# A change to a kernel

A Trainium2 kernel in raw Bass. Each change is traced through the code before it is run; then its result is given, and at the end why.

## The inputs

From the reference program:

~~~python
kernel_name = 'mk_decoder_preln_d1_seqx_r4_e3e38f'
~~~

The reference program's inputs, by name, type and shape:

~~~text
x: float32 [8, 112, 512]
ctx_2048: float32 [8, 375, 512]
L0_attn_Wq: float32 [512, 512]
L0_attn_Wkv: float32 [512, 256]
L0_attn_Wo: float32 [512, 512]
L0_attn_bo: float32 [512]
L0_xattn_q_w: float32 [512, 512]
L0_xattn_q_b: float32 [512]
L0_xattn_k_w: float32 [512, 512]
L0_xattn_k_b: float32 [512]
L0_xattn_v_w: float32 [512, 512]
L0_xattn_v_b: float32 [512]
L0_xattn_k_img_w: float32 [512, 512]
L0_xattn_k_img_b: float32 [512]
L0_xattn_v_img_w: float32 [512, 512]
L0_xattn_v_img_b: float32 [512]
L0_xattn_o_w: float32 [512, 512]
L0_xattn_o_b: float32 [512]
L0_xattn_norm_q_w: float32 [512]
L0_xattn_norm_k_w: float32 [512]
L0_xattn_norm_k_img_w: float32 [512]
L0_ffn_Wg: float32 [8, 512, 512]
L0_ffn_Wu: float32 [8, 512, 512]
L0_ffn_Wd: float32 [8, 512, 512]
L0_ffn_Wr: float32 [512, 8]
L0_ffn_temperature: float32 [1]
~~~

## The kernel

This version passes the check below. Parts that the changes do not touch are left out, as marked.

~~~python
from contextlib import ExitStack
import numpy as np
import concourse.bass as bass
from concourse import mybir
F32 = mybir.dt.float32
F32R = mybir.dt.float32r
ALU = mybir.AluOpType
ACT = mybir.ActivationFunctionType
AX = mybir.AxisListType
P = 128
B, S, D = 8, 112, 512
C = D // P
NH, HD = 16, 32
G = 4
R = NH // G
# ... lines 16 to 18 left out
KEYS = IMGP + TXT
TILE = [P, P, KEYS - 2 * P]
CKEYS = 3 * P
# ... lines 22 to 27 left out
NTOK = B * S
# ... lines 29 to 38 left out
def due(value):
    return not isinstance(value, int) or value > 0
# ... lines 41 to 47 left out
        self.start, self.per = self.base + self.n, per
# ... lines 49 to 52 left out
def decoder(nc, x, ctxT, ctx_txt, ctx_last, wkv, wo_attn, bo8, wkT, wkiT, wvT, wviT, wqT, woT, ob, cols,
            wg, wu, wd, wr, out):
    with ExitStack() as ctx:
        base = 16640
        end = 229368
        def at(name, offset, shape, dt=F32):
            size = int(np.prod(shape[1:])) * 4
            assert base + offset + size <= end and offset % 32 == 0, (name, offset, size)
            return nc.alloc_sbuf_tensor_at(name, list(shape), dt, offset=base + offset)
# ... lines 62 to 75 left out
        rm = at("rm", 1920, [S, B])
        meanT = at("meanT", 1952, [P, C, B])
        vT = at("vT", 2080, [P, B])
        vrep = at("vrep", 2112, [P, G, B])
        mcorr = at("mcorr", 2240, [P, B])
        vlast = at("vlast", 2496, [B, D])
        tril = at("tril", 5120, [P, E, E])
        KT0, VV0, QF0 = 5376, 5376 + 48128, 5376 + 48128 + 49152
        KT = at("KT", KT0, [P, C, B, KEYS])
        VV = at("VV", VV0, [P, B, 3, D])
        wk_hi, wk_lo = pair("wk", VV0, [P, C, D])
        txt_raw = [at(f"txt_raw{t}", VV0 + 16384 + 7552 * t, [P, C, TXTN]) for t in range(2)]
        txt_hi, txt_lo = pair("txt", VV0 + 31488, [P, C, TXTN])
        A0 = QF0
        wki_hi, wki_lo = pair("wki", A0, [P, C, D])
        wv_hi, wv_lo = pair("wv", A0 + 16384, [P, C, D])
        wvi_hi, wvi_lo = pair("wvi", A0 + 32768, [P, C, D])
        woA = at("woA", A0 + 32768, [P, G, D])
        wvA = at("wvA", A0 + 40960, [P, C, P])
        rep = at("rep", A0 + 43008, [P, G, R, HD])
        o8 = at("o8", A0 + 45056, [B, D])
        CT0 = A0 + 49152
# ... lines 98 to 103 stand in the diff
        sel = at("sel", CT0 + 16384, [B, B, S])
        QF = at("QF", QF0, [P, C, NTOK])
        X1 = QF0 + 14336
        xt1_hi, xt1_lo = pair("xt1", X1, [P, C, NTOK])
# ... lines 108 to 115 stand in the diff
        nmax, psums, prec = (at(n, 4544 + 128 * i, [S, G, R, 2]) for i, n in enumerate(("nmax", "psums", "prec")))
        nmr = at("nmr", 4928, [S, B])
        wo_raw = at("wo_raw", QF0 + 28672, [P, C, D])
        prob = [at(f"prob{i}", QF0 + 36864 + 6016 * i, [S, R, KEYS]) for i in range(4)]
        wo_hi, wo_lo = pair("wo", QF0 + 60928, [P, C, D])
        ks_hi, ks_lo = zip(*(pair(f"ks{i}", X1 + 66560 + 3008 * i, [P, KEYS]) for i in range(2)))
        vs_hi, vs_lo = zip(*(pair(f"vs{i}", X1 + 72576 + 3072 * i, [P, 3, P]) for i in range(2)))
        xn2 = [at(f"xn2_{i}", KT0 + 43008 + 2048 * i, [S, D]) for i in range(2)]
        X0 = (end - base - 16384) // 32 * 32
        X = at("X", X0, [S, B, D])
        ot_hi, ot_lo = zip(*(pair(f"ot{i}", VV0 + 16384 + 3584 * i, [P, C, S]) for i in range(4)))
        r0 = QF0 + 77312
        zT = at("zT", X1, [E, NTOK])
        wr_hi, wr_lo = pair("wr", r0, [P, C, WRP])
        rank2 = at("rank2", r0 + 2304, [P, NT, E, E])
        z, inh, dist, zone, fb, rnk = (at(n, r0 + 4096 + 224 * i, [P, NT, E])
                                       for i, n in enumerate(("z", "inh", "dist", "zone", "fb", "rnk")))
        s1, s2 = (at(n, r0 + 5440 + 32 * i, [P, NT]) for i, n in enumerate(("s1", "s2")))
        xt_hi, xt_lo = pair("xt", KT0, [P, C, NTOK])
        acc = at("acc", KT0 + 28672, [P, NT, D])
        silu = [at(f"silu{i}", KT0 + 43008 + 2048 * i, [P, 4 * P]) for i in range(2)]
        wtok = at("wtok", KT0 + 47104, [P, NT, E])
        h_hi, h_lo = pair("h", QF0, [P, FC, NTOK])
        e_raw = [at(f"e_raw{i}", QF0 + 28672 + 8192 * i, [P, C, D]) for i in range(3)]
        eu, ed, eg = ([pair(f"{n}{i}", (VV0, QF0 + 53248)[i] + 16384 * k, [P, C, D]) for i in range(2)]
                      for k, n in enumerate(("eu", "ed", "eg")))
        hf = [at(f"hf{i}", QF0 + 102400 + 2048 * i, [P, 4 * P]) for i in range(2)]
        ps = ctx.enter_context(nc.psum_tensor("ps", [P, 8, 512], F32))
        (d_wk, d_x, d_small, d_attn, d_wq, d_ob, d_wo, d_acc, d_wr, d_out, d_vl) = (
            sem(n) for n in ("d_wk", "d_x", "d_small", "d_attn", "d_wq", "d_ob", "d_wo", "d_acc", "d_wr", "d_out", "d_vl"))
        d_txt = [sem(f"d_txt{t}") for t in range(2)]
        d_w = [sem(f"d_w{i}") for i in range(2)]
        d_ctx = [sem(f"d_ctx{i}") for i in range(2)]
# ... lines 149 to 178 left out
        ctx_hi_done = sem("ctx_hi_done")
        ctx_lo_done = sem("ctx_lo_done")
# ... lines 181 to 186 left out
        k_fin = sem("k_fin")
        vl_mm = sem("vl_mm")
        vl_done = sem("vl_done")
        wq_hi_done = sem("wq_hi_done")
        wq_lo_done = sem("wq_lo_done")
# ... lines 192 to 197 left out
        q_sum = sem("q_sum")
        qss_mm = sem("qss_mm")
        qx_done = sem("qx_done")
        qr_done = sem("qr_done")
        q_fin = sem("q_fin")
        ob_done = sem("ob_done")
        qs_zero = sem("qs_zero")
        sk_qhi = sem("sk_qhi")
        sk_hi = sem("sk_hi")
        sk_klo = sem("sk_klo")
        sk_qlo = sem("sk_qlo")
        s_mm = sem("s_mm")
# ... lines 210 to 252 left out
        ds = bass.ds
        def row(t, b):
            return t[:, ds(b, 1), :].rearrange("p a n -> p (a n)")
        def mm3(pe, o, wh, wl, xh, xl, first, last):
            pe.matmul(o, wh, xh, start=first, stop=False)
            pe.matmul(o, wh, xl, start=False, stop=False)
            return pe.matmul(o, wl, xh, start=False, stop=last)
# ... lines 260 to 265 left out
        n_acc = 1 + sum(1 for i in range(1, NTOK) if i % S == 0 or i % P == 0)
        block = ctx.enter_context(nc.Block())
        @block.sync
        def _(sp):
            sp.dma_start(wk_raw[:], wkT).then_inc(d_wk, 16)
            sp.dma_start(txt_raw[0][:], ctx_txt[0]).then_inc(d_txt[0], 16)
            sp.dma_start(X[:], x.rearrange("b q d -> q b d")).then_inc(d_x, 16)
            sp.dma_start(col[:], cols).then_inc(d_small, 16)
            sp.dma_start(wr_raw[:], wr.rearrange("(c p) e -> p c e", p=P)).then_inc(d_wr, 16)
            sp.dma_start(txt_raw[1][:], ctx_txt[1]).then_inc(d_txt[1], 16)
            sp.dma_start(wvA[:], wkv.rearrange("(c p) n -> p c n", p=P)[:, :, P:2 * P]).then_inc(d_attn, 16)
            sp.dma_start(woA[:], wo_attn.rearrange("(g p) n -> p g n", p=P)).then_inc(d_attn, 16)
            sp.dma_start(o8[:], bo8).then_inc(d_attn, 16)
            sp.dma_start(w_slot[0][:], wkiT).then_inc(d_w[0], 16)
            sp.dma_start(w_slot[1][:], wvT).then_inc(d_w[1], 16)
            sp.wait_ge(w_lo_done, 1)
            sp.dma_start(w_slot[0][:], wviT).then_inc(d_w[0], 16)
            sp.wait_ge(wk_lo_done, 1)
            def load_ctx(b, i, par):
                if due(b - 1):
                    sp.wait_ge(ctx_lo_done, b - 1)
                sp.dma_start(ctx_raw[par][:], ctxT[ds(b, 1)].rearrange("a p c n -> (a p) c n")).then_inc(d_ctx[par], 16)
            load_ctx(0, 0, 0)
            load_ctx(1, 0, 1)
# ... lines 290 to 298 stand in the diff
            for b in range(B):
                sp.dma_start(VV[0:1, b, 2, :], vlast[b:b + 1, :]).then_inc(d_vl, 16)
            sp.wait_ge(q_mm, 2 * C)
            sp.dma_start(wo_raw[:], woT).then_inc(d_wo, 16)
            sp.wait_ge(wo_lo_done, 1)
            def load_e(e, i, par):
                for k, w in enumerate((wg, wu, wd)):
                    if due(3 * e + k - 2):
                        sp.wait_ge(e_lo_done, 3 * e + k - 2)
                    if isinstance(e, int) and 3 * e + k == 1:
                        sp.wait_ge(t_mm, 3 * B * G)
                    sp.dma_start(e_raw[k][:], w[ds(e, 1)].rearrange("a (c p) n -> p (a c) n", p=P)).then_inc(d_e[k], 16)
            load_e(0, 0, 0)
            flat = 0
            while flat < NTOK:
                b, s = divmod(flat, S)
                t, p = divmod(flat, P)
                n = min(S - s, P - p)
                if s == 0:
                    sp.wait_ge(x2_done, b + 1)
                sp.dma_start(acc[p:p + n, t, :], X[s:s + n, b, :]).then_inc(d_acc, 16)
                flat += n
            load_e(1, 0, 1)
            pairs(sp, 1, E // 2, load_e)
            for j in range(NT):
                if due(NT * (E - 1) + j + 1):
                    sp.wait_ge(acc_done, NT * (E - 1) + j + 1)
                sp.dma_start(out[j * P:(j + 1) * P, :], acc[:, j, :]).then_inc(d_out, 16)
            sp.wait_ge(d_out, 16 * NT)
        @block.tensor
        def _(pe):
            def ktxt(u):
# ... lines 331 to 333 left out
                if due(u - 3):
# ... lines 335 to 368 left out
            for b in range(B):
                if due(b - 3):
                    pe.wait_ge(x1_done, b - 3)
                pe.matmul(ps[0:S, 4 + b % 4, :], sel[:, b, :], o8[:, :], start=True, stop=True).then_inc(a5_mm, 1)
            def sumsq(b):
                pe.wait_ge(k_sum, b + 1)
                if due(b):
                    pe.wait_ge(kx_done, b)
                pe.matmul(ps[:, 7, 0:KEYS], ones[:, :], ksum[:, :], start=True, stop=True).then_inc(ss_mm, 1)
            def values(b, par, t, last=False):
                if due(3 * b + t - 2):
                    pe.wait_ge(v_evac, 3 * b + t - 2)
                wh, wl = (wv_hi, wv_lo) if t == 2 else (wvi_hi, wvi_lo)
                for k in range(C):
                    mm = mm3(pe, ps[:, 4 + t, :], ctx_hi[par][:, k, t * P:(t + 1) * P],
                             ctx_lo[par][:, k, t * P:(t + 1) * P], wh[:, k, :], wl[:, k, :], k == 0, k == C - 1)
                mm.then_inc(vl_mm if last else v_mm, 1)
            def project(b, i, par, first=False):
                pe.wait_ge(ctx_lo_done, b + 1)
                for c in range(C):
                    pe.wait_ge(k_evac, 5 + 4 * b + c)
                    for k in range(C):
                        mm = mm3(pe, ps[:, c, 0:IMGP], wki_hi[:, k, c * P:(c + 1) * P], wki_lo[:, k, c * P:(c + 1) * P],
                                 ctx_hi[par][:, k, 0:IMGP], ctx_lo[par][:, k, 0:IMGP], k == 0, k == C - 1)
# ... lines 393 to 402 left out
            pe.wait_ge(ctx_lo_done, B + 1)
            values(B, 0, 0, True)
            sumsq(B - 1)
            def transpose_x(b, src, bank, done, free, out_sem):
                pe.wait_ge(done, b + 1)
                if due(b - 1):
# ... lines 409 to 414 left out
            def qsumsq(h):
                pe.wait_ge(q_sum, h + 1)
                pe.wait_ge(q_evac, 4 * h + 1)
                pe.matmul(ps[:, 2 + 2 * h, 0:HALF], ones[:, :], qsum[:, :], start=True, stop=True).then_inc(qss_mm, 1)
            for b in range(B // 2):
                transpose_x(b, xn1, b % 2, xn1_done, xt1_lo_done, x1t_mm)
            pe.wait_ge(wq_lo_done, 1)
            for u in range(2 * C):
                h, c = divmod(u, C)
                bank = 2 + 2 * h + c
                pe.wait_ge(xt1_lo_done, B // 2 * (h + 1))
                if u == 2:
                    pe.wait_ge(v_evac, 3 * B)
                    pe.wait_ge(vl_done, 1)
                if bank == 7:
                    pe.wait_ge(kx_done, B)
                if h == 1 and c < 2:
                    pe.wait_ge(q_evac, 3 + c)
                for k in range(C):
                    mm = mm3(pe, ps[:, bank, 0:HALF], wq_hi[:, k, c * P:(c + 1) * P], wq_lo[:, k, c * P:(c + 1) * P],
                             xt1_hi[:, k, h * HALF:(h + 1) * HALF], xt1_lo[:, k, h * HALF:(h + 1) * HALF],
                             k == 0, k == C - 1)
# ... lines 437 to 445 stand in the diff
                pe.wait_ge(sk_qlo, 4 * n + 4)
                if due(8 * (n - 1) + 4 * a + 4):
                    pe.wait_ge(exp_done, 8 * (n - 1) + 4 * a + 4)
                s = g % 2
                for r in (2 * a, 2 * a + 1):
                    rows, o = slice(HD * r, HD * r + HD), ps[0:S, r, 0:KEYS]
                    pe.matmul(o, qs_hi[s][:, r, :], ks_hi[s][:, :], start=True, stop=False)
                    pe.matmul(o, qs_hi[s][:, r, :], ks_lo[s][:, :], start=False, stop=False)
                    mm = pe.matmul(o, qs_lo[s][rows, :], ks_hi[s][rows, :], start=False, stop=True)
                mm.then_inc(s_mm, 1)
            def turn(n, g, t):
                m = 3 * n + t
                pe.wait_ge(norm_done, 4 * n + 4)
                if due(m - 1):
                    pe.wait_ge(pt_lo_done, m - 1)
                k = TILE[t]
                for r in range(R):
                    mm = pe.transpose(ps[0:k, 4 + (g + t) % 2, r * S:(r + 1) * S], prob[g][:, r, t * P:t * P + k],
                                      ident[0:S, 0:S])
                mm.then_inc(t_mm, 1)
            def pv(n, g, t):
# ... lines 467 to 469 left out
                if due(4 * (n - 1)):
                    pe.wait_ge(diag_done, 4 * (n - 1))
                k, v, p, o = TILE[t], g % 2, t, ps[:, 6 + g % 2, 0:R * S]
                mm = mm3(pe, o, vs_hi[v][0:k, t, :], vs_lo[v][0:k, t, :], pt_hi[p][0:k, :], pt_lo[p][0:k, :],
                         t == 0, t == 2)
                mm.then_inc(pv_mm, 1)
            def project_out(b):
                pe.wait_ge(ot_lo_done, b + 1)
                if due(b - 3):
                    pe.wait_ge(x2_done, b - 3)
                for k in range(C):
                    mm = mm3(pe, ps[0:S, b % 4, :], ot_hi[b % 4][:, k, :], ot_lo[b % 4][:, k, :],
                             wo_hi[:, k, :], wo_lo[:, k, :], k == 0, k == C - 1)
                mm.then_inc(o_mm, 1)
            def attend(b, first=False, last=False):
                for g in range(G):
                    n = 4 * b + g
                    for t in range(3):
                        turn(n, g, t)
                        if t < 2 and not (last and g + 2 >= G):
                            scores(n + 2, (g + 2) % G, t)
                        if not (first and 3 * g + t < 2):
                            back = (t - 2) // 3
                            pv(n + back, (g + back) % G, (t - 2) % 3)
            pe.wait_ge(qx_done, 1)
# ... lines 495 to 500 stand in the diff
            with pe.Fori(1, B - 1) as b:
                attend(b)
            attend(B - 1, last=True)
            pe.wait_ge(wo_lo_done, 1)
            pe.wait_ge(exp_done, 8 * B * G)
            project_out(0)
            pv(B * G - 1, G - 1, 1)
            project_out(1)
            pv(B * G - 1, G - 1, 2)
            def logits(h):
                pe.wait_ge(wr_lo_done, 1)
                pe.wait_ge(xt_lo_done, B // 2 * (h + 1))
                pe.wait_ge(diag_done, 4 * B * G)
                for k in range(C):
                    mm = mm3(pe, ps[0:WRP, 6 + h, 0:HALF], wr_hi[:, k, :], wr_lo[:, k, :],
                             xt_hi[:, k, h * HALF:(h + 1) * HALF], xt_lo[:, k, h * HALF:(h + 1) * HALF], k == 0, k == C - 1)
                mm.then_inc(z_mm, 1)
            for b in range(2, B + 2):
                if b < B:
                    project_out(b)
                if b == B:
# ... lines 522 to 528 left out
            def gate_up(e, par, part, c):
                n = 8 * e + 4 * part + c
                t0, nt = PART[part]
                if due(n - 1):
# ... lines 533 to 538 left out
            def down(e, par, part):
                pe.wait_ge(h_lo_done, 8 * e + 4 * part + 4)
                for j in range(4 * part, (4, NT)[part]):
                    d = NT * e + j
                    if due(d - 1):
# ... lines 544 to 548 left out
            def expert(e, i, par, last=False):
# ... lines 550 to 556 left out
                if not last:
# ... lines 558 to 578 left out
        def _(act):
            own = Count()
            act.preload_act_table_set("natural_log_exp_and_others")
            def hi(o, i):
                return act.activation(o, i, ACT.Copy)
            def root(r, t):
                act.activation(r, t, ACT.Ln).then_inc(act_own, 1)
                act.wait_ge(act_own, own.next())
                return act.activation(r, r, ACT.Exp, scale=-0.5)
            act.wait_ge(d_wk, 16)
            hi(wk_hi[:], wk_raw[:]).then_inc(wk_hi_done, 1)
            act.wait_ge(d_txt[0], 16)
            hi(txt_hi[:], txt_raw[0][:]).then_inc(txt_hi_done, 1)
            def ktxt_out(u):
                t, c = divmod(u, C)
                act.wait_ge(ktxt_mm, u + 1)
                act.activation(KT[:, c, t * TB:(t + 1) * TB, IMGP:KEYS],
                               ps[:, c, 0:TXTN].rearrange("p (b n) -> p b n", b=TB), ACT.Identity,
                               bias=col[:, KB + c:KB + c + 1]).then_inc(k_evac, 1)
            act.wait_ge(d_small, 16)
            for u in range(3):
                ktxt_out(u)
            act.wait_ge(ktxt_mm, 4)
            act.wait_ge(d_txt[1], 16)
            act.wait_ge(txt_lo_done, 1)
            hi(txt_hi[:], txt_raw[1][:]).then_inc(txt_hi_done, 1)
            ktxt_out(3)
            act.wait_ge(ln0_x, 1)
            root(lnr0[:], lnx[:]).then_inc(ln0_r, 1)
            act.wait_ge(d_w[0], 16)
            hi(wki_hi[:], w_slot[0][:]).then_inc(w_hi_done, 1)
            ktxt_out(4)
            act.wait_ge(d_w[1], 16)
            hi(wv_hi[:], w_slot[1][:]).then_inc(w_hi_done, 1)
            for u in range(5, 8):
                ktxt_out(u)
            act.wait_ge(a5_mm, B)
            act.wait_ge(d_w[0], 32)
            hi(wvi_hi[:], w_slot[0][:]).then_inc(w_hi_done, 1)
            def split_ctx(b, par, count, n=CKEYS):
                if due(count):
# ... lines 620 to 626 stand in the diff
            root(lnr0[:], lnx[:]).then_inc(ln1_r, 1)
            def read_project(b, i, par, first=False, last=False):
                if last:
                    split_ctx(B, 0, 16 * (B // 2 + 1), P)
                else:
                    split_ctx(b + 1, 1 - par, 16 * (i + 1 + par))
                for c in range(C):
                    act.wait_ge(ktxt_mm, 2 * C + C * b + c + 1)
                    act.activation(KT[:, c, ds(b, 1), 0:IMGP].rearrange("p a n -> p (a n)"), ps[:, c, 0:IMGP],
                                   ACT.Identity, bias=col[:, KIB + c:KIB + c + 1]).then_inc(k_evac, 1)
                if not first:
                    if due(b):
                        act.wait_ge(kx_done, b)
                    act.activation(kr0[:], kx[:], ACT.Ln).then_inc(act_own, 1)
                    act.wait_ge(act_own, own.next())
                    act.activation(kr0[:], kr0[:], ACT.Exp, scale=-0.5).then_inc(kr_done, 1)
                for t in range(3):
                    act.wait_ge(v_mm, 3 * b + t + 1)
                    act.activation(VV[:, ds(b, 1), t, :].rearrange("p a n -> p (a n)"), ps[:, 4 + t, :],
                                   ACT.Copy).then_inc(v_evac, 1)
            read_project(0, 0, 0, True)
            read_project(1, 0, 1)
            with act.Fori(1, B // 2 - 1) as i:
                own.enter(i, 1, 2)
                for par in range(2):
                    read_project(2 * i + par, i, par)
            own.leave(B // 2 - 2)
            read_project(B - 2, B // 2 - 1, 0)
# ... lines 655 to 660 stand in the diff
                act.wait_ge(x1t_mm, b + 1)
                hi(xt1_hi[:, :, b * S:(b + 1) * S], ps[:, b % 2, 0:C * S].rearrange("p (c n) -> p c n", c=C))\
                    .then_inc(xt1_hi_done, 1)
            for b in range(B // 2):
                xt1_hi_part(b)
            for u in range(2 * C):
                h, c = divmod(u, C)
                act.wait_ge(q_mm, u + 1)
                act.activation(QF[:, c, h * HALF:(h + 1) * HALF], ps[:, 2 + 2 * h + c, 0:HALF], ACT.Identity,
                               bias=col[:, QB + c:QB + c + 1]).then_inc(q_evac, 1)
                if h == 0:
                    xt1_hi_part(B // 2 + c)
# ... lines 673 to 690 stand in the diff
                    act.wait_ge(pv_mm, 3 * n - 3)
                act.activation(vs_hi[g % 2][:, :, :],
                               VV[:, ds(b, 1), :, g * P:(g + 1) * P].rearrange("p a t n -> p (a t) n"),
                               ACT.Copy).then_inc(vs_hi_done, 1)
            def exps(n, g, a):
                act.wait_ge(max_done, 4 * n + 2 * a + 2)
                if due(3 * n - 9):
                    act.wait_ge(t_mm, 3 * n - 9)
                for r in (2 * a, 2 * a + 1):
                    for kind, (k0, k1) in enumerate(((0, IMG), (IMGP, KEYS))):
                        act.activation(prob[g][:, r, k0:k1], ps[0:S, r, k0:k1], ACT.Exp, bias=nmax[:, g, r, kind:kind + 1],
                                       accum_out=psums[:, g, r, kind:kind + 1]).then_inc(exp_done, 1)
            def pt_hi_part(n, g, t):
                m, k = 3 * n + t, TILE[t]
                act.wait_ge(t_mm, m + 1)
                if due(m - 2):
                    act.wait_ge(pv_mm, m - 2)
                hi(pt_hi[t][0:k, :], ps[0:k, 4 + (g + t) % 2, 0:R * S]).then_inc(pt_hi_done, 1)
            def split_o(b):
                if due(b - 3):
                    act.wait_ge(o_mm, b - 3)
                hi(ot_hi[b % 4][:, :, :], QF[:, :, b * S:(b + 1) * S]).then_inc(ot_hi_done, 1)
            def attend(b, last=False):
                for g in range(G):
                    n = 4 * b + g
                    pt_hi_part(n, g, 0)
                    stage_v(b, g)
                    if not last or g + 3 < G:
                        stage_kq(b + (g + 3) // G, (g + 3) % G)
                    if last and g == G - 1:
                        split_o(1)
                    pt_hi_part(n, g, 1)
                    if not last or g + 2 < G:
                        exps(n + 2, (g + 2) % G, 0)
                    elif g == 2:
                        act.wait_ge(d_wo, 16)
                        hi(wo_hi[:], wo_raw[:]).then_inc(wo_hi_done, 1)
                    elif g == G - 1:
                        split_o(2)
                    pt_hi_part(n, g, 2)
                    if not last or g + 2 < G:
# ... lines 732 to 749 stand in the diff
            with act.Fori(1, B - 1) as b:
                attend(b)
            attend(B - 1, last=True)
            def split_e(e, par, k, count):
                if due(count):
                    act.wait_ge(d_e[k], count)
                w = (eg, eu, ed)[k]
                act.activation(w[par][0][:], e_raw[k][:], ACT.Copy).then_inc(e_hi_done, 1)
            for b in range(1, B + 3):
                if b >= 3:
                    c = b - 3
                    act.wait_ge(x2t_mm, c + 1)
                    hi(xt_hi[:, :, c * S:(c + 1) * S], ps[:, 4 + c % 2, 0:C * S].rearrange("p (c n) -> p c n", c=C))\
                        .then_inc(xt_hi_done, 1)
                if b + 2 < B:
                    split_o(b + 2)
                if b <= B:
                    c = b - 1
                    act.wait_ge(ln2_x, b)
                    root(lnr0[:, c:b], lnx[:, c:b]).then_inc(ln2_r, 1)
                    act.wait_ge(ln2_done, b)
                    if due(c - 1):
# ... lines 772 to 776 left out
                if b == 6:
                    act.wait_ge(wr_zero, 1)
                    act.wait_ge(d_wr, 16)
                    hi(wr_hi[:, :, 0:E], wr_raw[:, :, :]).then_inc(wr_hi_done, 1)
                if b == B:
                    act.wait_ge(z_mm, 1)
                    act.activation(zT[:, 0:HALF], ps[0:E, 6, 0:HALF], ACT.Copy).then_inc(zt_done, 1)
            act.wait_ge(z_mm, 2)
            act.activation(zT[:, HALF:NTOK], ps[0:E, 7, 0:HALF], ACT.Copy).then_inc(zt_done, 1)
# ... lines 786 to 790 left out
            def unit(n, nt):
                act.wait_ge(gate_mm, n + 1)
                if due(n - 1):
                    act.wait_ge(hf_done, n - 1)
                return nt
            def gate_up(e, part, c, first=False):
# ... lines 797 to 801 left out
                if due(NT * e - 3 if part == 0 else NT * e):
                    act.wait_ge(down_mm, NT * e - 3 if part == 0 else NT * e)
                hi(h_hi[:, c, t0:t0 + nt], hf[c % 2][:, 0:nt]).then_inc(h_hi_done, 1)
            def expert(e, i, par, last=False):
                for c in range(1, FC):
                    gate_up(e, 0, c)
                    if not last:
                        if due(NT * e):
# ... lines 810 to 813 left out
                if not last:
# ... lines 815 to 824 left out
        def _(dve):
            own = Count()
            def lo(o, i, hi_):
                return dve.tensor_tensor(o, i, f(hi_), ALU.subtract)
# ... lines 829 to 845 left out
            lo(wk_lo[:], wk_raw[:], wk_hi[:]).then_inc(wk_lo_done, 1)
            dve.wait_ge(txt_hi_done, 1)
            lo(txt_lo[:], txt_raw[0][:], txt_hi[:]).then_inc(txt_lo_done, 1)
# ... lines 849 to 857 left out
            lo(txt_lo[:], txt_raw[1][:], txt_hi[:]).then_inc(txt_lo_done, 1)
            dve.wait_ge(d_small, 16)
            dve.tensor_scalar(qscale[:], col[:, NQ:NQ + C], float(HD) ** -0.5, None, ALU.mult).then_inc(dve_own, 1)
# ... lines 861 to 864 left out
            dve.tensor_copy(rep[:], ident[:].rearrange("p (g d) -> p g d", g=G).unsqueeze(2).to_broadcast([P, G, R, HD]))\
# ... lines 866 to 873 left out
            lo(wki_lo[:], w_slot[0][:], wki_hi[:]).then_inc(w_lo_done, 1)
# ... lines 875 to 879 left out
            lo(wv_lo[:], w_slot[1][:], wv_hi[:]).then_inc(w_lo_done, 1)
# ... lines 881 to 886 left out
            lo(wvi_lo[:], w_slot[0][:], wvi_hi[:]).then_inc(w_lo_done, 1)
            dve.wait_ge(ctx_hi_done, 1)
            lo(ctx_lo[0][:], ctx_raw[0][:], ctx_hi[0][:]).then_inc(ctx_lo_done, 1)
            dve.wait_ge(x1_done, B)
            ln_sums(range(B))
            dve.tensor_scalar(lnx[:], mv[:, :, 1], LN_EPS, None, ALU.add).then_inc(ln1_x, 1)
            dve.wait_ge(ln1_r, 1)
            refine(rstd[:], lnr0[:], lna[:], lnx[:]).then_inc(dve_own, 1)
            dve.wait_ge(dve_own, own.next())
            def key_norm(b):
                dve.wait_ge(ss_mm, b + 1)
                if due(b):
                    dve.wait_ge(kr_done, b)
                dve.tensor_scalar(kx[:], ps[:, 7, 0:KEYS], 1.0 / D, RMS_EPS, ALU.mult, ALU.add).then_inc(kx_done, 1)
                dve.wait_ge(kr_done, b + 1)
                refine(ka[:], kr0[:], ka[:], kx[:]).then_inc(dve_own, 1)
                dve.wait_ge(dve_own, own.next())
                for c in range(C):
                    for k0, k1, w in ((0, IMGP, NKI), (IMGP, KEYS, NK)):
                        kt = KT[:, c, ds(b, 1), k0:k1].rearrange("p a n -> p (a n)")
                        dve.scalar_tensor_tensor(kt, kt, col[:, w + c:w + c + 1], ka[:, k0:k1], ALU.mult, ALU.mult)\
                           .then_inc(k_fin, 1)
# ... lines 909 to 915 stand in the diff
                    key_norm(b - 1)
            project(0, 0, 0, True)
            project(1, 0, 1)
            with dve.Fori(1, B // 2 - 1) as i:
                own.enter(i, 1, 6)
                for par in range(2):
                    project(2 * i + par, i, par)
            own.leave(B // 2 - 2)
            project(B - 2, B // 2 - 1, 0)
            project(B - 1, B // 2 - 1, 1, last=True)
            def x1_norm(b):
                if due(b - 1):
                    dve.wait_ge(x1t_mm, b - 1)
                dve.tensor_scalar(xn1[b % 2][:], X[:, b, :], mv[:, b, 0:1], rstd[:, b:b + 1], ALU.subtract, ALU.mult)\
                   .then_inc(xn1_done, 1)
            def xt1_lo_part(b):
                dve.wait_ge(xt1_hi_done, b + 1)
                lo(xt1_lo[:, :, b * S:(b + 1) * S], ps[:, b % 2, 0:C * S].rearrange("p (c n) -> p c n", c=C),
                   xt1_hi[:, :, b * S:(b + 1) * S]).then_inc(xt1_lo_done, 1)
# ... lines 935 to 948 stand in the diff
                dve.wait_ge(qr_done, h + 1)
                refine(qa[:], qr0[:], qa[:], qx[:]).then_inc(dve_own, 1)
                dve.wait_ge(dve_own, own.next())
                for c in range(C):
                    qf = QF[:, c, h * HALF:(h + 1) * HALF]
                    dve.scalar_tensor_tensor(qf, qf, qscale[:, c:c + 1], qa[:], ALU.mult, ALU.mult).then_inc(q_fin, 1)
# ... lines 955 to 963 stand in the diff
                    dve.tensor_tensor(qsum[:], qf, qf, ALU.mult).then_inc(dve_own, 1)
                    dve.wait_ge(dve_own, own.next())
                else:
                    dve.tensor_tensor(qsq[:], qf, qf, ALU.mult).then_inc(dve_own, 1)
                    dve.wait_ge(dve_own, own.next())
                    ins = dve.tensor_tensor(qsum[:], qsum[:], qsq[:], ALU.add)
                    if c < C - 1:
                        ins.then_inc(dve_own, 1)
# ... lines 972 to 991 stand in the diff
                    dve.tensor_reduce(nmax[:, g, 2 * a:2 * a + 2, kind], ps[0:S, 2 * a:2 * a + 2, k0:k1], AX.X, ALU.max,
                                      negate=True).then_inc(max_done, 1)
            def reciprocals(n, g, a):
                dve.wait_ge(exp_done, 8 * n + 4 * a + 4)
                dve.reciprocal(prec[:, g, 2 * a:2 * a + 2, :], psums[:, g, 2 * a:2 * a + 2, :]).then_inc(rec_done, 1)
            def pt_lo_part(n, g, t):
                m, k, s = 3 * n + t, TILE[t], (g + t) % 2
                dve.wait_ge(pt_hi_done, m + 1)
                lo(pt_lo[t][0:k, :], ps[0:k, 4 + s, 0:R * S], pt_hi[t][0:k, :]).then_inc(pt_lo_done, 1)
            def diagonal(b, g):
                n = 4 * b + g
                dve.wait_ge(pv_mm, 3 * n + 3)
                for r in range(R):
                    rows = slice(HD * r, HD * r + HD)
                    dve.tensor_scalar(QF[rows, g, ds(b * S, S)], ps[rows, 6 + g % 2, r * S:(r + 1) * S], vbsum[rows, g:g + 1],
                                      None, ALU.add).then_inc(diag_done, 1)
            def attend(b, first=False, last=False):
                for g in range(G):
                    n = 4 * b + g
                    pt_lo_part(n, g, 0)
                    if not last or g + 1 < G:
                        reciprocals(n + 1, (g + 1) % G, 1)
                    if not last or g + 2 < G:
                        maxima(n + 2, (g + 2) % G, 0)
                    pt_lo_part(n, g, 1)
                    if not last or g + 2 < G:
                        maxima(n + 2, (g + 2) % G, 1)
                    if not last or g + 3 < G:
                        split_q(b + (g + 3) // G, (g + 3) % G)
                    pt_lo_part(n, g, 2)
                    if not last or g + 2 < G:
                        reciprocals(n + 2, (g + 2) % G, 0)
                    if not (first and g == 0):
                        diagonal(b - (g == 0), (g - 1) % G)
# ... lines 1026 to 1040 stand in the diff
            for a in range(2):
# ... lines 1042 to 1048 stand in the diff
            attend(B - 1, last=True)
            dve.wait_ge(s_mm, 2 * B * G)
            dve.memset(f(wr_hi[:]), 0.0).then_inc(dve_own, 1)
            dve.wait_ge(dve_own, own.next())
            dve.memset(f(wr_lo[:]), 0.0).then_inc(wr_zero, 1)
            diagonal(B - 1, 3)
            for b in range(1, B + 3):
                c = b - 1
                if b <= B:
                    dve.wait_ge(o_mm, b)
                    dve.tensor_tensor(X[:, c, :], ps[0:S, c % 4, :], X[:, c, :], ALU.add).then_inc(x2_done, 1)
                    dve.wait_ge(x2_done, b)
                    ln_sums([c])
                    dve.tensor_scalar(lnx[:, c:b], mv[:, c, 1:2], LN_EPS, None, ALU.add).then_inc(ln2_x, 1)
                if b >= 3:
                    t = b - 3
                    dve.wait_ge(xt_hi_done, t + 1)
                    lo(xt_lo[:, :, t * S:(t + 1) * S], ps[:, 4 + t % 2, 0:C * S].rearrange("p (c n) -> p c n", c=C),
                       xt_hi[:, :, t * S:(t + 1) * S]).then_inc(xt_lo_done, 1)
                if b == B - 1:
                    dve.wait_ge(wr_hi_done, 1)
                    dve.wait_ge(wr_zero, 1)
                    lo(wr_lo[:, :, 0:E], wr_raw[:, :, :], wr_hi[:, :, 0:E]).then_inc(wr_lo_done, 1)
# ... lines 1072 to 1140 left out
            def gate_up(e, part, c):
# ... lines 1142 to 1145 left out
                if due(n - 1):
                    dve.wait_ge(h_hi_done, n - 1)
                if due(n - 1):
# ... lines 1149 to 1152 left out
                lo(h_lo[:, c, t0:t0 + nt], hf[c % 2][:, 0:nt], h_hi[:, c, t0:t0 + nt]).then_inc(h_lo_done, 1)
            def add(e, par, part):
                for j in range(4 * part, (4, NT)[part]):
                    d = NT * e + j
                    dve.wait_ge(down_mm, d + 1)
                    if due(d - NT + 1):
                        dve.wait_ge(acc_done, d - NT + 1)
                    dve.scalar_tensor_tensor(acc[:, j, :], ps[:, 4 + (par + j) % 2, :],
                                             wtok[:, j, ds(e, 1)], acc[:, j, :], ALU.mult, ALU.add)\
                       .then_inc(acc_done, 1)
            def expert(e, i, par, last=False):
# ... lines 1164 to 1169 left out
                if not last:
# ... lines 1171 to 1179 left out
        def _(pool):
# ... lines 1181 to 1193 left out
            def square_sum(b, first=False):
                for c in range(C):
                    kt = KT[:, c, ds(b, 1), :].rearrange("p a n -> p (a n)")
                    pool.wait_ge(k_evac, 2 * C + C * b + c + 1)
                    if c == 0:
                        if due(b):
# ... lines 1200 to 1216 left out
            def add_bias(b):
                pool.wait_ge(xn1_done, b + 1)
                pool.tensor_tensor(X[:, b, :], X[:, b, :], ob_sb[:], ALU.add).then_inc(ob_done, 1)
# ... lines 1220 to 1222 left out
            for c in range(C):
                qf = QF[:, c, 0:HALF]
# ... lines 1225 to 1228 left out
                else:
# ... lines 1230 to 1235 left out
                    else:
                        ins.then_inc(q_sum, 1)
            pool.wait_ge(wq_lo_done, 1)
            for b in range(B // 2, B):
                add_bias(b)
            pool.wait_ge(ob_done, B)
            for i in range(2):
                pool.memset(f(qs_hi[i][:]), 0.0).then_inc(qs_zero, 1)
            pool.wait_ge(q_mm, 2 * C)
            pool.wait_ge(q_sum, 2)
# ... lines 1246 to 1249 left out
            def k_lo(b, g):
                n = 4 * b + g
                pool.wait_ge(sk_hi, 3 * n + 1)
                pool.tensor_tensor(ks_lo[g % 2][:, :], KT[:, g, ds(b, 1), :].rearrange("p a n -> p (a n)"),
                                   f(ks_hi[g % 2][:, :]), ALU.subtract).then_inc(sk_klo, 1)
            def v_lo(b, g):
                n = 4 * b + g
                pool.wait_ge(vs_hi_done, n + 1)
                pool.tensor_tensor(vs_lo[g % 2][:, :, :], VV[:, ds(b, 1), :, g * P:(g + 1) * P].rearrange("p a t n -> p (a t) n"),
# ... lines 1259 to 1265 left out
            def attend(b, last=False):
                for g in range(G):
                    n = 4 * b + g
                    v_lo(b, g)
                    if not last or g + 1 < G:
                        normalise(n + 1, (g + 1) % G, 1)
                    if not last or g + 3 < G:
                        k_lo(b + (g + 3) // G, (g + 3) % G)
                    if not last or g + 2 < G:
# ... lines 1275 to 1284 left out
            attend(B - 1, last=True)
            def o_lo(b):
                pool.wait_ge(ot_hi_done, b + 1)
                pool.tensor_tensor(ot_lo[b % 4][:, :, :], QF[:, :, b * S:(b + 1) * S], f(ot_hi[b % 4][:, :, :]), ALU.subtract)\
# ... lines 1289 to 1304 left out
NAMES = ("x", "ctxT", "ctx_txt", "ctx_last", "wkv", "wo_attn", "bo8", "wkT", "wkiT", "wvT", "wviT", "wqT", "woT", "ob",
         "cols", "wg", "wu", "wd", "wr")
def lay_out(i):
    c = np.asarray(i["ctx_2048"])
    t = c.transpose(0, 2, 1).reshape(B, C, P, CTX).transpose(0, 2, 1, 3)
    ctxT = np.zeros((B, P, C, CKEYS), c.dtype)
# ... lines 1311 to 1313 left out
    ctx_last = np.zeros((P, C, P), c.dtype)
    ctx_last[..., :B] = t[..., IMG - 1].transpose(1, 2, 0)
    def wT(w):
        return np.asarray(w).T.reshape(C, P, D).transpose(1, 0, 2)
# ... lines 1318 to 1323 left out
    arrays = (i["x"], ctxT, ctx_txt, ctx_last, i["L0_attn_Wkv"], i["L0_attn_Wo"],
              np.broadcast_to(np.asarray(i["L0_attn_bo"]), (B, D)),
              wT(i[x + "k_w"]), wT(i[x + "k_img_w"]), wT(i[x + "v_w"]), wT(i[x + "v_img_w"]), wT(i[x + "q_w"]),
              wT(i[x + "o_w"]), np.broadcast_to(np.asarray(i[x + "o_b"]), (S, D)), cols,
              i["L0_ffn_Wg"], i["L0_ffn_Wu"], i["L0_ffn_Wd"], i["L0_ffn_Wr"])
    return {n: np.ascontiguousarray(a) for n, a in zip(NAMES, arrays)}
def kernel(**inputs):
# ... lines 1331 to 1335 left out
    out = nc.dram_tensor("out", (NTOK, D), F32, kind="ExternalOutput").ap()
    decoder(nc, *args, out)
    r = run_bass_kernel_spmd(nc, [arrays], core_ids=[0])
    return r.results[0]["out"].reshape(B, S, D)
~~~

## The check

Each version is built for the chip and then run in the instruction-level simulator with its race detector on. The run must end, and the outputs must be finite and agree with the reference within bounds. A version can fail by a data race, a semaphore race, a deadlock, NaN or inf, wrong values, a read of memory that it has not written, or a refusal by the build. The simulator fills memory that was never written with NaN and refuses most reads of bytes that still belong to an earlier tile. The race detector takes semaphore waits and drains, with what follows from them, as order. Queue order serves between TensorE's matmuls and transposes, except in the row-tile case below; on another engine it does not order a compute instruction's write after an earlier compute instruction's read, whatever the distance. It also counts as data races, when nothing orders them, two engines on one PSUM bank and 32-partition quadrant, reads included; two matmuls from different row tiles of one tiling mode into one bank and quadrant; and two Pool instructions in which different Q7 cores both read or both write the same 16 partitions, the cores being counted from each operand's start partition. A wait on an engine's compute instruction covers its earlier compute instructions. Most reads of SBUF or PSUM bytes last written under another tensor's name are refused, padding included.

## Change 1, to the kernel above

~~~diff
--- before.py
+++ after.py
@@ -98,6 +98,7 @@
         ctx_hi, ctx_lo = zip(*(pair(f"ctx{i}", CT0 + 12288 * i, [P, C, CKEYS]) for i in range(2)))
         w_slot = [at(f"w_slot{i}", CT0 + 8192 * i, [P, C, D]) for i in range(2)]
         ctx_raw = [at(f"ctx_raw{i}", CT0 + 24576 + 6144 * i, [P, C, CKEYS]) for i in range(2)]
+        last_raw = at("last_raw", CT0 + 32768, [P, C, P])
         wk_raw = at("wk_raw", CT0 + 24576, [P, C, D])
         KS0 = CT0 + 36864
         ksq, ksum, kx, kr0, ka = (at(n, KS0 + 1504 * i, [P, KEYS]) for i, n in enumerate(("ksq", "ksum", "kx", "kr0", "ka")))
@@ -108,8 +109,8 @@
         wq_hi, wq_lo = pair("wq", X1 + 28672, [P, C, D])
         qsq, qsum, qx, qr0, qa = (at(n, X1 + 45056 + 1792 * i, [P, HALF]) for i, n in enumerate(("qsq", "qsum", "qx", "qr0", "qa")))
         xn1 = [at(f"xn1_{i}", X1 + 54016 + 2048 * i, [S, D]) for i in range(2)]
-        wq_raw = at("wq_raw", X1 + 58112, [P, C, D])
-        ob_sb = at("ob_sb", X1 + 66304, [S, D])
+        wq_raw = at("wq_raw", CT0 + 24576, [P, C, D])
+        ob_sb = at("ob_sb", X1 + 69632, [S, D])
         pt_hi, pt_lo = zip(*(pair(f"pt{i}", X1 + 3584 * i, [P, R * S]) for i in range(3)))
         qs_hi = [at(f"qs{i}_hi", X1 + 62976 + 1792 * i, [P, R, S], F32R) for i in range(2)]
         qs_lo = [at(f"qs{i}_lo", 2496 + 448 * i, [P, S], F32R) for i in range(2)]
@@ -290,9 +291,9 @@
             pairs(sp, 1, B // 2, load_ctx)
             if due(B - 1):
                 sp.wait_ge(ctx_lo_done, B - 1)
-            sp.dma_start(ctx_raw[0][:, :, 0:P], ctx_last).then_inc(d_ctx[0], 16)
+            sp.dma_start(last_raw[:], ctx_last).then_inc(d_ctx[0], 16)
+            sp.dma_start(wq_raw[:], wqT).then_inc(d_wq, 16)
             sp.wait_ge(vl_mm, 1)
-            sp.dma_start(wq_raw[:], wqT).then_inc(d_wq, 16)
             sp.dma_start(ob_sb[:], ob).then_inc(d_ob, 16)
             sp.wait_ge(vl_done, 1)
             sp.wait_ge(v_evac, 3 * B)
@@ -437,9 +438,8 @@
                 mm.then_inc(q_mm, 1)
                 if h == 0:
                     transpose_x(B // 2 + c, xn1, c % 2, xn1_done, xt1_lo_done, x1t_mm)
-                if u == C + 1:
+                if u == C:
                     qsumsq(0)
-            qsumsq(1)
             def scores(n, g, a):
                 pe.wait_ge(sk_hi, 3 * n + 3)
                 pe.wait_ge(sk_klo, n + 1)
@@ -495,6 +495,8 @@
             for n in range(2):
                 for a in range(2):
                     scores(n, n, a)
+                if n == 0:
+                    qsumsq(1)
             pe.wait_ge(qx_done, 2)
             pe.wait_ge(q_evac, 2 * C)
             attend(0, first=True)
@@ -620,7 +622,7 @@
                     act.wait_ge(d_ctx[par], count)
                 if due(3 * (b - 1)):
                     act.wait_ge(v_mm, 3 * (b - 1))
-                hi(ctx_hi[par][:, :, 0:n], ctx_raw[par][:, :, 0:n]).then_inc(ctx_hi_done, 1)
+                hi(ctx_hi[par][:, :, 0:n], (ctx_raw[par] if n == CKEYS else last_raw)[:]).then_inc(ctx_hi_done, 1)
             act.wait_ge(w_lo_done, 3)
             split_ctx(0, 0, 16)
             act.wait_ge(ln1_x, 1)
@@ -655,6 +657,15 @@
             read_project(B - 1, B // 2 - 1, 1, last=True)
             act.wait_ge(vl_mm, 1)
             act.activation(vlast[:], ps[0:B, 4, :], ACT.Copy).then_inc(vl_done, 1)
+            def stage_kq(b, g):
+                n = 4 * b + g
+                if due(2 * n - 2):
+                    act.wait_ge(s_mm, 2 * n - 2)
+                act.activation(ks_hi[g % 2][:, :], KT[:, g, ds(b, 1), :].rearrange("p a n -> p (a n)"),
+                               ACT.Copy).then_inc(sk_hi, 1)
+                for r in range(R // 2):
+                    rows = slice(HD * r, HD * r + HD)
+                    act.activation(qs_hi[g % 2][rows, r, :], QF[rows, g, ds(b * S, S)], ACT.Copy).then_inc(sk_hi, 1)
             act.wait_ge(d_wq, 16)
             hi(wq_hi[:], wq_raw[:]).then_inc(wq_hi_done, 1)
             def xt1_hi_part(b):
@@ -673,18 +684,16 @@
                 if u == 0:
                     act.wait_ge(kx_done, B)
                     root(kr0[:], kx[:]).then_inc(kr_done, 1)
-                if u == C + 1:
+                if u == C:
                     act.wait_ge(qx_done, 1)
                     root(qr0[:], qx[:]).then_inc(qr_done, 1)
-            def stage_kq(b, g):
-                n = 4 * b + g
-                if due(2 * n - 2):
-                    act.wait_ge(s_mm, 2 * n - 2)
-                act.activation(ks_hi[g % 2][:, :], KT[:, g, ds(b, 1), :].rearrange("p a n -> p (a n)"),
-                               ACT.Copy).then_inc(sk_hi, 1)
-                for r in range(R // 2):
-                    rows = slice(HD * r, HD * r + HD)
-                    act.activation(qs_hi[g % 2][rows, r, :], QF[rows, g, ds(b * S, S)], ACT.Copy).then_inc(sk_hi, 1)
+                if u == 2 * C - 2:
+                    act.wait_ge(k_fin, 8 * B)
+                    act.wait_ge(q_fin, C)
+                    act.wait_ge(qs_zero, 2)
+                    act.wait_ge(ob_done, B)
+                if u >= 2 * C - 2:
+                    stage_kq(0, u - (2 * C - 2))
             def stage_v(b, g):
                 n = 4 * b + g
                 if due(3 * n - 3):
@@ -732,18 +741,14 @@
                         exps(n + 2, (g + 2) % G, 1)
                     elif g == 2:
                         split_o(0)
-            act.wait_ge(k_fin, 8 * B)
-            act.wait_ge(q_fin, 4)
-            act.wait_ge(qs_zero, 2)
-            act.wait_ge(ob_done, B)
-            stage_kq(0, 0)
-            stage_kq(0, 1)
-            act.wait_ge(qx_done, 2)
-            root(qr0[:], qx[:]).then_inc(qr_done, 1)
             act.wait_ge(d_vl, 16 * B)
+            act.wait_ge(q_sum, 2)
             for n in range(2):
                 for a in range(2):
                     exps(n, n, a)
+                if n == 0:
+                    act.wait_ge(qx_done, 2)
+                    root(qr0[:], qx[:]).then_inc(qr_done, 1)
             stage_kq(0, 2)
             act.wait_ge(q_fin, 8)
             attend(0)
@@ -909,7 +914,8 @@
             def project(b, i, par, first=False, last=False):
                 n = P if last else CKEYS
                 dve.wait_ge(ctx_hi_done, b + 2)
-                lo(ctx_lo[1 - par][:, :, 0:n], ctx_raw[1 - par][:, :, 0:n], ctx_hi[1 - par][:, :, 0:n]).then_inc(ctx_lo_done, 1)
+                lo(ctx_lo[1 - par][:, :, 0:n], (last_raw if last else ctx_raw[1 - par])[:], ctx_hi[1 - par][:, :, 0:n])\
+                    .then_inc(ctx_lo_done, 1)
                 if not first:
                     if due(8 * (b - 1)):
                         dve.wait_ge(k_fin, 8 * (b - 1))
@@ -935,14 +941,13 @@
             dve.wait_ge(vl_mm, 1)
             x1_norm(0)
             x1_norm(1)
+            dve.wait_ge(wq_hi_done, 1)
+            lo(wq_lo[:], wq_raw[:], wq_hi[:]).then_inc(wq_lo_done, 1)
             for b in range(B):
                 xt1_lo_part(b)
                 if b + 2 < B:
                     x1_norm(b + 2)
-                if b == 1:
-                    dve.wait_ge(wq_hi_done, 1)
-                    lo(wq_lo[:], wq_raw[:], wq_hi[:]).then_inc(wq_lo_done, 1)
-                if b == 4:
+                if b == 3:
                     dve.wait_ge(k_fin, 8 * (B - 1))
                     key_norm(B - 1)
             def q_norm(h):
@@ -955,9 +960,28 @@
             def q_mean(h):
                 dve.wait_ge(qss_mm, h + 1)
                 dve.tensor_scalar(qx[:], ps[:, 2 + 2 * h, 0:HALF], 1.0 / D, RMS_EPS, ALU.mult, ALU.add).then_inc(qx_done, 1)
+            def split_q(b, g):
+                n = 4 * b + g
+                if due(2 * n - 2):
+                    dve.wait_ge(s_mm, 2 * n - 2)
+                for r in range(R // 2, R):
+                    rows = slice(HD * r, HD * r + HD)
+                    dve.tensor_copy(qs_hi[g % 2][rows, r, :], QF[rows, g, ds(b * S, S)]).then_inc(sk_qhi, 1)
+                for r in range(R):
+                    rows = slice(HD * r, HD * r + HD)
+                    if r == 0:
+                        dve.wait_ge(sk_hi, 3 * n + 3)
+                    if r == R // 2:
+                        dve.wait_ge(sk_qhi, 2 * n + 2)
+                    lo(qs_lo[g % 2][rows, :], QF[rows, g, ds(b * S, S)], qs_hi[g % 2][rows, r, :]).then_inc(sk_qlo, 1)
             q_mean(0)
             q_norm(0)
             for c in range(C):
+                if c == C - 1:
+                    dve.wait_ge(d_vl, 16 * B)
+                    dve.wait_ge(qs_zero, 2)
+                    dve.wait_ge(q_fin, C)
+                    split_q(0, 0)
                 qf = QF[:, c, HALF:NTOK]
                 dve.wait_ge(q_evac, C + c + 1)
                 if c == 0:
@@ -972,20 +996,6 @@
                         dve.wait_ge(dve_own, own.next())
                     else:
                         ins.then_inc(q_sum, 1)
-            def split_q(b, g):
-                n = 4 * b + g
-                if due(2 * n - 2):
-                    dve.wait_ge(s_mm, 2 * n - 2)
-                for r in range(R // 2, R):
-                    rows = slice(HD * r, HD * r + HD)
-                    dve.tensor_copy(qs_hi[g % 2][rows, r, :], QF[rows, g, ds(b * S, S)]).then_inc(sk_qhi, 1)
-                for r in range(R):
-                    rows = slice(HD * r, HD * r + HD)
-                    if r == 0:
-                        dve.wait_ge(sk_hi, 3 * n + 3)
-                    if r == R // 2:
-                        dve.wait_ge(sk_qhi, 2 * n + 2)
-                    lo(qs_lo[g % 2][rows, :], QF[rows, g, ds(b * S, S)], qs_hi[g % 2][rows, r, :]).then_inc(sk_qlo, 1)
             def maxima(n, g, a):
                 dve.wait_ge(s_mm, 2 * n + a + 1)
                 for kind, (k0, k1) in enumerate(((0, IMG), (IMGP, KEYS))):
@@ -1026,15 +1036,10 @@
                     if last and g == 2:
                         dve.wait_ge(wo_hi_done, 1)
                         lo(wo_lo[:], wo_raw[:], wo_hi[:]).then_inc(wo_lo_done, 1)
-            dve.wait_ge(d_vl, 16 * B)
-            dve.wait_ge(qs_zero, 2)
-            dve.wait_ge(q_fin, 4)
-            split_q(0, 0)
             split_q(0, 1)
-            dve.wait_ge(q_fin, 4)
-            q_mean(1)
             for a in range(2):
                 maxima(0, 0, a)
+            q_mean(1)
             q_norm(1)
             reciprocals(0, 0, 0)
             reciprocals(0, 0, 1)
@@ -1042,7 +1047,7 @@
                 maxima(1, 1, a)
             split_q(0, 2)
             reciprocals(1, 1, 0)
-            dve.wait_ge(q_fin, 8)
+            dve.wait_ge(q_fin, 2 * C)
             attend(0, first=True)
             with dve.Fori(1, B - 1) as b:
                 attend(b)
~~~

### Trace

**Step 1. The hunks, in order.**
- Allocation: new `last_raw`, [P, C, P], at CT0+32768.
- `wq_raw` moves to CT0+24576; `ob_sb` moves to X1+69632.
- SP: the last context DMA targets `last_raw`. The `wq_raw` DMA moves ahead of `sp.wait_ge(vl_mm, 1)`.
- PE: `qsumsq(0)` runs after u = 4; `qsumsq(1)` (bank 4) moves between `scores(0,0,*)` and `scores(1,1,*)`.
- ACT `split_ctx`: reads `last_raw` when n is P.
- ACT: `stage_kq` is defined earlier and called at u = 6 and 7. The first root on `qr0` is at u = 4, the second after `exps(0,0,*)`. A wait on `q_sum` 2 is added.
- DVE `project`: the last split reads `last_raw`.
- DVE: the `wq_lo` split moves before the xt1 loop, and `key_norm(B-1)` moves to b = 3.
- DVE: `split_q(0,0)` moves into the h = 1 square loop at c = 3. `q_mean(1)` follows `maxima(0,0,*)`.

**Step 2. Byte ranges of the moved buffers.** Offsets are from CT0.
- The ctx pairs take 0 to 24576.
- `ctx_raw[i]` is at 24576 + 6144·i and holds 4·384·4 = 6144 bytes. So `ctx_raw[0]` is 24576 to 30720 and `ctx_raw[1]` is 30720 to 36864.
- `last_raw` holds 4·128·4 = 2048 bytes, 32768 to 34816, entirely inside `ctx_raw[1]`.
- `wq_raw` holds 8192 bytes, 24576 to 32768. That covers all of `ctx_raw[0]` and the first 2048 bytes of `ctx_raw[1]`.
- CT0 − X1 = 49152 − 14336 = 34816, so `ob_sb` is 34816 to 36864, the tail of `ctx_raw[1]`. It stops where KS0 starts.

`wq_raw`, `last_raw` and `ob_sb` are disjoint from each other. All three share bytes with the context staging slots, so the waits before their DMAs decide.

**Step 3. What does ctx_lo_done mean by value?** DVE raises it to 1 for context 0 before `project(0)`. `project(b)` waits `ctx_hi_done` b+2 and splits context b+1, giving value b+2. Context 6 is split in `project(5)`, giving 7. Context 7 is split in `project(6)`, giving 8. The last piece is split in `project(7)`, giving 9, which agrees with PE's `wait_ge(ctx_lo_done, B + 1)`.

**Step 4. Which slot holds which context?** `load_ctx(0, 0, 0)` and `load_ctx(1, 0, 1)` come first, then `pairs(sp, 1, B // 2, load_ctx)` covers 2 to 7. Even contexts use slot 0 and odd ones slot 1. The count `16 * (B // 2 + 1)` = 80 on `d_ctx[0]` confirms it: contexts 0, 2, 4, 6 and the last piece. Context 7 is therefore in `ctx_raw[1]`. Its load waits `ctx_lo_done` 6 and increments `d_ctx[1]` to 64.

**Step 5. Is context 7 finished when last_raw is written?** SP runs:
`sp.wait_ge(ctx_lo_done, B - 1)`
`sp.dma_start(last_raw[:], ctx_last)`
`sp.dma_start(wq_raw[:], wqT)`

The wait is for 7, so contexts 0 to 6 are split. In the old code the target was `ctx_raw[0][:, :, 0:P]`, slot 0, last used by context 6, and 7 was exactly enough. Slot 1 needs 8. Nothing between `load_ctx(7)` and the new DMA makes SP wait on `d_ctx[1]` or on 8. Could DVE's 7 imply that ACT has read context 7? ACT's split of context 7 is at the head of `read_project(6)`, after every K and V evacuation of batch 5. DVE's increment to 7 needs only `ctx_hi_done` 7, from the head of `read_project(5)`. So it does not.

**Step 6. The unordered accesses.**
- The DMA of context 7 into `ctx_raw[1]` and the DMA into `last_raw` both write CT0+32768 to 34816. Both are issued from SP with no completion wait between them. The Trainium skill's DMA page ("Two DMAs through the same engine are not ordered") says only a completion semaphore orders such writes.
- ACT's `hi(ctx_hi[1]...)` and DVE's `lo(ctx_lo[1]...)` for context 7 read those bytes with no order against the `last_raw` write.
- The `wq_raw` DMA has the same fault on CT0+30720 to 32768. Its old place after `wait_ge(vl_mm, 1)` implied value 9, and the move drops that.

By time, ACT reads context 7 a whole batch of matmuls later, so the new data would probably land first. ACT would then read bytes last written under another tensor's name. That is a second symptom of the same fault; the write-write pair comes earlier.

**Step 7. wq_raw against ctx_raw[0].** Slot 0's last reader is the split of context 6, covered by 7. The last piece now lives in `last_raw`, disjoint from `wq_raw`. This part is ordered.

**Step 8. ob_sb.** Its DMA follows `vl_mm` 1, which needs `ctx_lo_done` 9, so slot 1 is free. `ks_hi[1]` (X1+69568 to 71072) overlaps it. ACT waits `ob_done` B at u = 6, before `stage_kq(0, 1)` writes there.

**Step 9. Can the new orders deadlock?**
- DVE at b = 3 has issued `x1_norm(5)`, then waits `kr_done` 8. ACT supplies it at u = 0 after `xt1_hi_part(4)`, which needs `xn1_done` 5, already given.
- `split_q(0,0)` at c = 3 waits `sk_hi` 3, from ACT at u = 6. ACT needs `q_fin` 4 there, given by `q_norm(0)`.
- `q_norm(0)` needs `qr_done` 1, from ACT at u = 4. That needs `qx_done` 1 and so `qsumsq(0)`, issued once u = 4 is computed. Pool's h = 0 sums need `q_evac` up to 4, already given. No cycle appears.
- `qsumsq(1)` follows `scores(0,0,*)`. DVE takes `maxima(0,0,*)` before `q_mean(1)`, and ACT takes `exps(0,0,*)` before its second root. These agree.

**Step 10. PSUM banks.** `qsumsq(1)` writes bank 4, evacuated at `q_evac` 5. The early scores write banks 0 to 3. Bank 2 was read by `q_mean(0)`, ahead of `split_q(0,0)` on DVE, and the scores wait on that split through `sk_qlo`. No conflict found.

**Step 11. Weighing.** The `last_raw` and `wq_raw` DMAs are released one context too early for slot 1, on every schedule. The earliest conflict is DMA against DMA on `ctx_raw[1]`, then the reads of context 7. Were the race not reported first, a refused read under the wrong name would follow. The forecast is a data race.

Verdict before the run: it fails with a data race (chance of passing: 3 in 100).

### Result

The version failed with a data race.

~~~text
RaceCondition: Single-core race (core 0)
WRITE(last_raw_94) without proper synchronization with prior op WRITE(ctx_raw1_93) that updates d_ctx1 to 64, but this WRITE only waited on d_ctx1 >= 48. Both are SDMA packets (numbered per (queue, engine) ring, over the whole run, in the order their producers registered them): prior is packets on HWDGE queue of SP (qSPDynamicHW) engines 0,1,2,3,4,5,6,7,8,9,10,11,12,13,14,15 (#19 on engine 0); current is packets on HWDGE queue of SP (qSPDynamicHW) engines 0,1,2,3,4,5,6,7,8,9,10,11,12,13,14,15 (#20 on engine 0): same ring (engine 0), but no packet from #19 up to (not including) #20 carries DMB  [cut]
Prior Instruction I-234 :  SP DMACopy out=[dt.float32@ctx_raw1_93_set:[[1536, 128], [1, 1536]], R64[SP_bcreg0_lo:SP_bcreg0_hi]] in=[dt.float32@in_ctxT_set:R[SP_tmp_232][[1536, 128], [1, 1536]], R64[SP_bcreg0_lo:SP_bcreg0_hi]] queue=qSPDynamicHW mode=Copy oob_is_err=True cce_op=AluOpType.bypass single_packet=False ant_dge_precooked=True  update:S[d_ctx1]+=16
Current Instruction I-238 :  SP DMACopy wait:S[ctx_lo_done]>=7 out=[dt.float32@last_raw_94_set:[[512, 128], [1, 512]]] in=[dt.float32@in_ctx_last_set:[[512, 128], [1, 512]]] queue=qSPDynamicHW mode=Copy oob_is_err=True cce_op=AluOpType.bypass single_packet=False ant_dge_precooked=True  update:S[d_ctx0]+=16
~~~

## Trying a fix

Steps 5 and 6 found this fault: the message's `last_raw` write waits `ctx_lo_done` 7, hence only `d_ctx1` 48, while context 7's load raises it to 64. A repair must supply `ctx_lo_done` 8 before this DMA; the `wq_raw` DMA queued behind it then inherits the same order.

~~~diff
--- before.py
+++ after.py
@@ -290,6 +290,6 @@
             load_ctx(1, 0, 1)
             pairs(sp, 1, B // 2, load_ctx)
-            if due(B - 1):
-                sp.wait_ge(ctx_lo_done, B - 1)
+            if due(B):
+                sp.wait_ge(ctx_lo_done, B)
             sp.dma_start(last_raw[:], ctx_last).then_inc(d_ctx[0], 16)
             sp.dma_start(wq_raw[:], wqT).then_inc(d_wq, 16)
~~~

Value 8 follows DVE's split of context 7, which follows ACT's split and its wait for `d_ctx1` 64, so both DMAs come after the load and its readers. No deadlock is expected: value 8 comes from `project(6)`, while the last piece is first needed in `read_project(7)`. The byte ranges and bank orders recount cleanly. The remaining risk is a fault hidden in the moved query and score staging or in left-out lines, which weighs less than the evidence for a pass. Chance of passing: 85 in 100.

The patched version passed the check.

The run confirms that waiting for 8 removes the race and that no other fault appears; the patched version was not run on a chip. It cures the fault for both DMAs. It gives up overlap of the last piece's load with the splits of context 7. The code also suggests, untested, `last_raw` at CT0+24576 under the wait for 7, with `wq_raw` at CT0+26624 behind a wait for 8. So the wait for 8 before the `last_raw` DMA is needed only while `last_raw` lies in `ctx_raw[1]`; it is not the only possible repair.

## Why change 1 failed

The rule is that a later DMA on the same queue is not ordered after an earlier DMA's write. The full completion semaphore, or a wait that follows from it, orders the two; the Trainium skill's DMA page decides this.

Before the change the target was `ctx_raw[0][:, :, 0:P]`, last used by context 6, so 7 was enough. `wq_raw` was protected by `sp.wait_ge(vl_mm, 1)`.

A chip is exposed too: either DMA may replace part of context 7 before ACT and DVE read it, giving wrong keys and values. Not run.

The trace in hindsight. Steps 4, 5 and 6 decided it and hold. Step 6's second fault, the early `wq_raw` DMA, was not reported by itself; in the patched version the wait for 8 stands before it. The remark that a refused read could follow was not run.

Step 4 inferred the slots from `pairs`, whose body is left out, and confirmed them by the count. Step 9 touches Pool sums that are partly left out. The pass of the patched version bears out steps 8, 9 and 10 in the simulator: no deadlock, and no conflict over `ob_sb` or the PSUM banks.

To carry over. When a DMA destination moves to other bytes, or the DMA moves ahead of a wait, recompute the semaphore value that marks the last use of every buffer it now overlaps.
